# A change to a kernel

A Trainium2 kernel in Tile. Each change is traced through the code before it is run; then its result is given, and at the end why.

## The kernel

This version passes the check below. Parts that the changes do not touch are left out, as marked.

~~~python
from contextlib import ExitStack
import concourse.bass as bass
import concourse.tile as tile
from concourse import mybir
from concourse.masks import make_identity
from concourse._compat import with_exitstack
F32 = mybir.dt.float32
BF16 = mybir.dt.bfloat16
I32 = mybir.dt.int32
AF = mybir.ActivationFunctionType
OP = mybir.AluOpType
AX = mybir.AxisListType
PSUM = bass.MemoryType.PSUM
# ... lines 14 to 19 stand in the diff
    ctx: ExitStack,
    tc: tile.TileContext,
    x: bass.AP,
    src: bass.AP,
    dst: bass.AP,
    g0_W0: bass.AP,
    g0_b0: bass.AP,
    g0_W1: bass.AP,
    g0_b1: bass.AP,
    g0_W2: bass.AP,
    g0_b2: bass.AP,
    f0_gate_w: bass.AP,
    f0_gate_b: bass.AP,
    f0_w1: bass.AP,
    f0_b1: bass.AP,
    f0_w2: bass.AP,
    f0_b2: bass.AP,
    f0_gamma: bass.AP,
    f0_beta: bass.AP,
    g1_W: bass.AP,
    g1_Wl: bass.AP,
    g1_Wr: bass.AP,
    g1_b: bass.AP,
    f1_gate_w: bass.AP,
    f1_gate_b: bass.AP,
    f1_w1: bass.AP,
    f1_b1: bass.AP,
    f1_w2: bass.AP,
    f1_b2: bass.AP,
    out: bass.AP,
):
    nc = tc.nc
    N, D = x.shape
    (NE,) = src.shape
    NT = -(-N // P)
    NP = NT * P
    LAST = N - (NT - 1) * P
    DC = D // P
    EC = -(-NE // P)
    NBATCH = -(-EC // CB)
    ECP = NBATCH * CB
    BLK = [(s, min(512, NP - s)) for s in range(0, NP, 512)]
    KG = 5
    assert NT % KG == 0 and LAST < P and D == 256
    assert (NP + 1) * NP + CB * P < 1 << 24
# ... lines 65 to 83 stand in the diff
        t = pool.tile([P, n], F32, name=name)
# ... lines 85 to 113 stand in the diff
        nc.sync.dma_start(X[:, t0:t0 + 8, :],
                          x[t0 * P:(t0 + 8) * P, :].rearrange("(t p) d -> p t d", p=P))
    nc.sync.dma_start(X[:LAST, NT - 1, :], x[(NT - 1) * P:N, :])
    gconst = tc.tile_pool(name="gconst", bufs=1)
    gc = gconst.__enter__()
    gw, gb = [], []
    for i, (w, b) in enumerate(((g0_W0, g0_b0), (g0_W1, g0_b1), (g0_W2, g0_b2))):
        wt = gc.tile([P, DC, D], F32, name=f"g0w{i}")
# ... lines 122 to 127 stand in the diff
            tc.add_manual_dep(d.ins, e.ins.name, mybir.DependencyInfo(
                mybir.DependencyClass.Sync, mybir.DependencyReason.DATA), reason="cnt is written")
    with tc.tile_pool(name="edges", bufs=1) as ed, \
            tc.tile_pool(name="ework", bufs=2) as ew, \
            tc.tile_pool(name="ps_key", bufs=2, space=PSUM) as ps_key, \
            tc.tile_pool(name="ps_deg", bufs=1, space=PSUM) as ps_deg:
        idx_i = ed.tile([P, 2, ECP], I32, name="idx_i")
        nc.gpsimd.memset(idx_i, NP - 1)
        full = NE // EC
        for s, v in enumerate((src, dst)):
            nc.sync.dma_start(idx_i[:full, s, :EC],
                              v[0:full * EC].rearrange("(p c) -> p c", c=EC))
            if NE > full * EC:
                nc.sync.dma_start(idx_i[full:full + 1, s, :NE - full * EC],
                                  v[full * EC:NE].rearrange("(p c) -> p c", p=1))
        zero = ed.tile([P, NP], F32, name="zero")
        nc.vector.memset(zero, 0.0)
        wrote[:] = [nc.scalar.dma_start(
            cnt[k * P:(k + KG) * P, :].rearrange("(k p) n -> p k n", p=P),
            zero[:, None, :].to_broadcast([P, KG, NP])) for k in range(0, NT, KG)]
        wrote.append(nc.scalar.dma_start(cnt[NP:NP + 1, :], zero[0:1, :]))
        idx_f = ed.tile([P, 2, ECP], F32, name="idx_f")
        nc.vector.tensor_copy(idx_f, idx_i)
        key = ed.tile([P, ECP], F32, name="key")
        nc.vector.scalar_tensor_tensor(key, idx_f[:, 0, :], float(NP), idx_f[:, 1, :],
                                       op0=OP.mult, op1=OP.add)
        lo_i = ed.tile([P, 2, ECP], I32, name="lo_i")
        hi_i = ed.tile([P, 2, ECP], I32, name="hi_i")
        nc.vector.tensor_single_scalar(lo_i, idx_i, P - 1, op=OP.bitwise_and)
        nc.vector.tensor_single_scalar(hi_i, idx_i, 7, op=OP.logical_shift_right)
        lo = ed.tile([P, 2, ECP], BF16, name="lo")
        hi = ed.tile([P, 2, ECP], BF16, name="hi")
        nc.vector.tensor_copy(lo, lo_i)
        nc.vector.tensor_copy(hi, hi_i)
        io_i = ed.tile([P, P], I32, name="io_i")
        nc.gpsimd.iota(io_i, pattern=[[1, P]], base=0, channel_multiplier=0)
        io_b = ed.tile([P, P], BF16, name="io_b")
        nc.vector.tensor_copy(io_b, io_i)
        BIG = 2 * CB * P
        wt_i = ed.tile([P, (2 * CB - 1) * P], I32, name="wt_i")
        nc.gpsimd.iota(wt_i, pattern=[[1, (2 * CB - 1) * P]], base=-(CB - 1) * P,
                       channel_multiplier=-1)
        weight = ed.tile([P, (2 * CB - 1) * P], F32, name="weight")
        nc.vector.tensor_scalar(weight, wt_i, 0.0, float(1 - BIG), op0=OP.is_lt, op1=OP.mult)
        nc.vector.tensor_scalar(weight, weight, float(BIG), None, op0=OP.add)
        dump_i = ed.tile([P, CB], I32, name="dump_i")
        nc.gpsimd.iota(dump_i, pattern=[[P, CB]], base=DUMP, channel_multiplier=1)
# ... lines 175 to 177 left out
        for b in range(NBATCH):
            c0 = b * CB
            krow = ps_key.tile([P, CB, P], F32, name="krow")
            for c in range(CB):
                nc.tensor.transpose(krow[:, c, :], key[:, c0 + c:c0 + c + 1].to_broadcast([P, P]), ident)
            s = ew.tile([P, CB], F32, name="eqs")
            for c in range(CB):
                junk = ew.tile([P, CB * P], BF16, name="junk")
                w0 = (CB - 1 - c) * P
                nc.vector.scalar_tensor_tensor(
                    junk, krow.rearrange("p c q -> p (c q)"), key[:, c0 + c:c0 + c + 1],
                    weight[:, w0:w0 + CB * P], op0=OP.is_equal, op1=OP.mult, accum_out=s[:, c:c + 1])
            s_i = ew.tile([P, CB], I32, name="s_i")
            nc.vector.tensor_copy(s_i, s)
            nc.vector.tensor_single_scalar(s_i, s_i, BIG - 1, op=OP.bitwise_and)
            again = ew.tile([P, CB], F32, name="again")
            nc.vector.tensor_scalar(again, s_i, 1.0, None, op0=OP.min)
            n_eq = ew.tile([P, CB], F32, name="n_eq", bufs=3)
            nc.vector.tensor_scalar(n_eq, s, 1.0 / BIG, None, op0=OP.mult)
            off = ew.tile([P, CB], F32, name="off")
            nc.vector.tensor_sub(off, dump, key[:, c0:c0 + CB])
            nc.vector.tensor_mul(off, off, again)
            at = ew.tile([P, CB], I32, name="at", bufs=3)
            nc.vector.tensor_tensor(at, off, key[:, c0:c0 + CB], op=OP.add)
            sent = []
            for c in range(CB):
                d = nc.gpsimd.indirect_dma_start(
                    out=cnt_flat, out_offset=bass.IndirectOffsetOnAxis(ap=at[:, c:c + 1], axis=0),
                    in_=n_eq[:, c:c + 1], in_offset=None, compute_op=OP.add)
                for e in sent:
                    tc.declare_no_dep(d.ins, e.ins, reason="edges of a batch go to different places")
                behind(d)
                sent.append(d)
            wrote[:] = sent
            for s in range(2):
                oh_lo = ew.tile([P, CB, P], BF16, name="oh_lo")
                nc.vector.tensor_tensor(
                    oh_lo, io_b[:, None, :].to_broadcast([P, CB, P]),
                    lo[:, s, c0:c0 + CB][:, :, None].to_broadcast([P, CB, P]), op=OP.is_equal)
                oh_hi = ew.tile([P, CB, NT], BF16, name="oh_hi")
                nc.vector.tensor_tensor(
                    oh_hi, io_b[:, None, :NT].to_broadcast([P, CB, NT]),
                    hi[:, s, c0:c0 + CB][:, :, None].to_broadcast([P, CB, NT]), op=OP.is_equal)
                for c in range(CB):
                    nc.tensor.matmul(deg[s], oh_lo[:, c, :], oh_hi[:, c, :],
                                     start=(b == 0 and c == 0),
                                     stop=(b == NBATCH - 1 and c == CB - 1))
        for s, n in enumerate((ns, nd)):
# ... lines 226 to 248 stand in the diff
                            nc.tensor.matmul(agg[f][:, :w], hin[:, kg + k, f * P:(f + 1) * P], a[:, k, :],
                                             start=(kg + k == 0), stop=(kg + k == NT - 1))
                aT = gp.tile([P, DC, 512], F32, name="aT")
                nc.vector.tensor_copy(aT[:, 0, :w], agg[0][:, :w])
                nc.scalar.copy(aT[:, 1, :w], agg[1][:, :w])
                for u in range(w // P):
                    t = s0 // P + u
                    po = ps_gout.tile([P, D], F32, name="gout")
                    for f in range(DC):
                        nc.tensor.matmul(po, aT[:, f, u * P:(u + 1) * P], gw[layer][:, f, :],
                                         start=(f == 0), stop=(f == DC - 1))
                    y = gp.tile([P, D], F32, name="gy", bufs=3)
# ... lines 261 to 269 stand in the diff
            pt = ps.tile([P, DC, P], F32, name="misc", tag="misc", bufs=2)
            for f in range(DC):
                nc.tensor.transpose(pt[:, f, :], H[:, t, f * P:(f + 1) * P], ident)
            if t % 2:
# ... lines 274 to 396 stand in the diff
        nc.sync.dma_start(wlr[0:NH, :], g1_Wl)
        nc.sync.dma_start(wlr[NH:2 * NH, :], g1_Wr)
        flat = HA.rearrange("p t d -> p (t d)")
        xT = flat[:OD, 0:NP]
        xa = flat[:, NP:NP + NT * (OD + 1)].rearrange("p (t o) -> p t o", o=OD + 1)
        er = g1.tile([P, NT, NH], F32, name="er")
        er02 = g1.tile([P, NT, NH], F32, name="er02")
        wlrT = g1.tile([OD, 2 * NH], F32, name="wlrT")
        wlb = g1.tile([OD, NH, P], F32, name="wlb")
        with tc.tile_pool(name="ps_pre", bufs=2, space=PSUM) as ps:
            transposed(HA, ps)
            pw = ps.tile([OD, 2 * NH], F32, name="pw", bufs=1)
            nc.tensor.transpose(pw, wlr, ident[:2 * NH, :2 * NH])
            nc.vector.tensor_copy(wlrT, pw)
            nc.vector.tensor_copy(wlb, wlrT[:, 0:NH, None].to_broadcast([OD, NH, P]))
            nc.vector.memset(xa[:, :, OD:OD + 1], 1.0)
            for s0, w in BLK:
                px = ps.tile([OD, 512], F32, name="px")
                for f in range(DC):
                    nc.tensor.matmul(px[:, :w], wg[:, f, :], hT[:, f, s0:s0 + w],
                                     start=(f == 0), stop=(f == DC - 1))
                nc.scalar.copy(xT[:, s0:s0 + w], px[:, :w])
            pe = ps.tile([P, NT, NH], F32, name="pe", bufs=1)
            for t in range(NT):
                px = ps.tile([P, OD], F32, name="px", tag="px")
                for f in range(DC):
                    nc.tensor.matmul(px, hT[:, f, t * P:(t + 1) * P], wg[:, f, :],
                                     start=(f == 0), stop=(f == DC - 1))
                nc.vector.tensor_copy(xa[:, t, 0:OD], px)
                nc.tensor.matmul(pe[:, t, :], xT[:, t * P:(t + 1) * P], wlrT[:, NH:2 * NH],
                                 start=True, stop=True)
            nc.vector.tensor_copy(er, pe)
            nc.vector.tensor_scalar(er02, er, 0.2, None, op0=OP.mult)
# ... lines 430 to 435 stand in the diff
                for h in range(NH):
                    pl = ps_gm.tile([P, 512], F32, name="pl", tag="gm")
                    nc.tensor.matmul(pl[:, :w], wlb[:, h, :], xT[:, s0:s0 + w], start=True, stop=True)
# ... lines 439 to 445 stand in the diff
                        pc = ps_cnt.tile([P, w], F32, name="pc", tag="pc")
                        for i in range(ns_):
                            nc.tensor.transpose(pc[:, i * P:(i + 1) * P], a[:, i, k * P:(k + 1) * P], ident)
                        e1 = gp.tile([P, NH, w], F32, name="e1", tag="e1", bufs=3)
                        e2 = gp.tile([P, NH, w], F32, name="e2", tag="e2")
                        for h in range(NH):
                            nc.scalar.activation(e1[:, h, :], elb[:, h, :], AF.Exp, bias=er[:, t, h:h + 1])
                            nc.scalar.activation(e2[:, h, :], elb[:, h, :], AF.Exp,
                                                 bias=er02[:, t, h:h + 1], scale=0.2)
                        nc.vector.tensor_tensor(e1, e1, e2, op=OP.max)
                        nc.vector.scalar_tensor_tensor(e1, e1, FLT_MAX, pc[:, None, :].to_broadcast([P, NH, w]),
                                                       op0=OP.min, op1=OP.mult)
                        for h in range(NH):
                            nc.tensor.matmul(att[h][:, :w], xa[:, t, :], e1[:, h, :],
                                             start=(t == 0), stop=(t == NT - 1))
                oT = gp.tile([OD + 1, NH, 512], F32, name="oT", bufs=1)
                for h in range(NH):
                    if h % 2:
                        nc.vector.tensor_copy(oT[:, h, :w], att[h][:, :w])
                    else:
                        nc.scalar.copy(oT[:, h, :w], att[h][:, :w])
                for i in range(ns_):
                    t = s0 // P + i
                    po = ps_gm.tile([P, NH, OD + 1], F32, name="po", tag="gm")
                    for h in range(NH):
                        nc.tensor.transpose(po[:, h, :], oT[:, h, i * P:(i + 1) * P],
                                            ident[:OD + 1, :OD + 1])
                    rs = gp.tile([P, NH], F32, name="rs")
                    nc.vector.tensor_scalar(rs, po[:, :, OD], 1e-12, None, op0=OP.max)
                    nc.vector.reciprocal(rs, rs)
                    g = gp.tile([P, NH, OD], F32, name="g")
                    nc.vector.tensor_tensor(g, po[:, :, 0:OD], rs[:, :, None].to_broadcast([P, NH, OD]),
                                            op=OP.mult)
                    nc.vector.tensor_tensor(g, g, gbias[:, None, :].to_broadcast([P, NH, OD]), op=OP.add)
                    gm = gp.tile([P, NH, OD], F32, name="gmin")
                    nc.vector.tensor_scalar(gm, g, 0.0, None, op0=OP.min)
                    nc.scalar.activation(gm, gm, AF.Exp)
# ... lines 483 to 510 stand in the diff
        'L1_ffn_gate_w', 'L1_ffn_gate_b', 'L1_ffn_W1', 'L1_ffn_b1', 'L1_ffn_W2', 'L1_ffn_b2']
def kernel(**inputs):
    import numpy as _np
    import concourse.bacc as _bacc
    from concourse.bass_utils import run_bass_kernel_spmd as _run
    nc = _bacc.Bacc("TRN2", target_bir_lowering=False, num_devices=1)
    arrays, args = {}, []
    for name in _INS:
        a = _np.ascontiguousarray(inputs[name])
        arrays[f"in_{name}_dram"] = a
        args.append(nc.dram_tensor(f"in_{name}_dram", a.shape, mybir.dt.from_np(a.dtype), kind="ExternalInput").ap())
    args.append(nc.dram_tensor("out_0_dram", tuple(inputs["x"].shape), F32, kind="ExternalOutput").ap())
    with tile.TileContext(nc) as tc:
        kernel_body(tc, *args)
    r = _run(nc, [arrays], core_ids=[0])
    return r.results[0]["out_0_dram"]
~~~

## The check

Each version is built for the chip and then run in the instruction-level simulator with its race detector on. The run must end, and the outputs must be finite and agree with the reference within bounds. A version can fail by a data race, a semaphore race, a deadlock, NaN or inf, wrong values, a read of memory that it has not written, or a refusal by the build. The simulator fills memory that was never written with NaN and refuses most reads of bytes that still belong to an earlier tile. Tile gives a tile its slot at its first write; tiles of one tag take their slots in the order in which the code first writes them, while other ready work may be reordered; a deadlock over slots is found when the kernel is built.

## Change 1, to the kernel above

~~~diff
--- before.py
+++ after.py
@@ -14,6 +14,7 @@
 DRAM = bass.MemoryType.DRAM
 P = 128
 CB = 8
+DM = 264
 FLT_MAX = 3.4028234663852886e38
 @with_exitstack
 def kernel_body(
@@ -65,19 +66,18 @@
     consts = ctx.enter_context(tc.tile_pool(name="consts", bufs=1))
     state = ctx.enter_context(tc.tile_pool(name="state", bufs=1))
     small = ctx.enter_context(tc.tile_pool(name="small", bufs=2))
-    loads = ctx.enter_context(tc.tile_pool(name="loads", bufs=4))
-    wpool = ctx.enter_context(tc.tile_pool(name="wpool", bufs=2))
     dram = ctx.enter_context(tc.tile_pool(name="dram", bufs=1, space=DRAM))
     cnt = dram.tile([NP + 1, NP], F32, name="cnt")
     cnt_flat = cnt.rearrange("r (c u) -> (r c) u", u=1)
     DUMP = NP * NP
+    assert NT * P == NP and DM > D + 4
     ident = consts.tile([P, P], F32, name="ident")
     make_identity(nc, ident)
     X = state.tile([P, NT, D], F32, name="X")
-    HA = state.tile([P, NT, D], F32, name="HA")
-    HB = state.tile([P, NT * D], F32, name="HB")
-    HBn = HB.rearrange("p (t d) -> p t d", d=D)
-    hT = HB.rearrange("p (c n) -> p c n", c=DC)
+    HA = state.tile([P, NT, DM], F32, name="HA")
+    HB = state.tile([P, NT * DM], F32, name="HB")
+    HBn = HB.rearrange("p (t d) -> p t d", d=DM)
+    hT = HB[:, :DC * NP].rearrange("p (c n) -> p c n", c=DC)
     ns = consts.tile([P, NT], F32, name="ns")
     nd = consts.tile([P, NT], F32, name="nd")
     def row_bcast(v, n, name, pool=consts):
@@ -85,29 +85,29 @@
         nc.sync.dma_start(t, bass.AP(tensor=v.tensor, offset=v.offset, ap=[[0, P], [1, n]]))
         return t
     def rsqrt(o, v, n):
-        s = small.tile([P, n], F32, name="rs_s")
+        s = small.tile([P, n], F32, name="rs_s", tag="rs_s")
         nc.scalar.activation(s, v, AF.Sqrt)
-        r = small.tile([P, n], F32, name="rs_r")
+        r = small.tile([P, n], F32, name="rs_r", tag="rs_r")
         nc.vector.reciprocal(r, s)
-        q = small.tile([P, n], F32, name="rs_q")
+        q = small.tile([P, n], F32, name="rs_q", tag="rs_q")
         nc.vector.tensor_mul(q, r, r)
         nc.vector.tensor_mul(q, q, v)
         nc.vector.tensor_scalar(q, q, -0.5, 1.5, op0=OP.mult, op1=OP.add)
         nc.vector.tensor_mul(o, r, q)
-    def moments(S):
-        mv = small.tile([P, NT, 2], F32, name="mv")
-        for t in range(NT):
+    def moments(S, t0=0, n=NT):
+        mv = small.tile([P, n, 2], F32, name="mv", tag="mv")
+        for i in range(n):
             st = small.tile([P, 6], F32, name="bnst", bufs=3)
-            nc.vector.bn_stats(st, S[:, t, :])
-            nc.vector.bn_aggr(mv[:, t, :], st)
-        v = small.tile([P, NT], F32, name="ve")
+            nc.vector.bn_stats(st, S[:, t0 + i, :D])
+            nc.vector.bn_aggr(mv[:, i, :], st)
+        v = small.tile([P, n], F32, name="ve", tag="ve")
         nc.vector.tensor_scalar(v, mv[:, :, 1], 1e-5, None, op0=OP.add)
-        r = small.tile([P, NT], F32, name="rstd")
-        rsqrt(r, v, NT)
+        r = small.tile([P, n], F32, name="rstd", tag="rstd")
+        rsqrt(r, v, n)
         return mv, r
-    def normalise(o, S, mv, r):
-        for t in range(NT):
-            nc.vector.tensor_scalar(o[:, t, :], S[:, t, :], mv[:, t, 0:1], r[:, t:t + 1],
+    def normalise(o, S, mv, r, t0=0, n=NT):
+        for i in range(n):
+            nc.vector.tensor_scalar(o[:, t0 + i, :D], S[:, t0 + i, :D], mv[:, i, 0:1], r[:, i:i + 1],
                                     op0=OP.subtract, op1=OP.mult)
     nc.vector.memset(X[:, NT - 1, :], 0.0)
     for t0 in range(0, NT - 1, 8):
@@ -122,6 +122,263 @@
         nc.sync.dma_start(wt, w.rearrange("(c p) f -> p c f", p=P))
         gw.append(wt)
         gb.append(row_bcast(b, D, f"g0b{i}", gc))
+    iota_i = consts.tile([P, P], I32, name="iota_i")
+    nc.gpsimd.iota(iota_i, pattern=[[1, P]], base=0, channel_multiplier=0)
+    iota_r = consts.tile([P, P], F32, name="iota_r")
+    nc.vector.tensor_copy(iota_r, iota_i)
+    part_i = consts.tile([P, 1], I32, name="part_i")
+    nc.gpsimd.iota(part_i, pattern=[[1, 1]], base=0, channel_multiplier=1)
+    part = consts.tile([P, 1], F32, name="part")
+    nc.vector.tensor_copy(part, part_i)
+    before = consts.tile([P, P], BF16, name="before")
+    nc.vector.tensor_scalar(before, iota_r, part, None, op0=OP.is_gt)
+    ones = consts.tile([P, P], BF16, name="ones")
+    nc.vector.memset(ones, 1.0)
+    ones_f = consts.tile([P, P], F32, name="ones_f")
+    nc.vector.memset(ones_f, 1.0)
+    part_b = consts.tile([P, P], F32, name="part_b")
+    nc.vector.tensor_copy(part_b, part.to_broadcast([P, P]))
+    real = consts.tile([P, 1], F32, name="real")
+    nc.vector.tensor_scalar(real, part, float(LAST), None, op0=OP.is_lt)
+    unreal = consts.tile([P, 1], F32, name="unreal")
+    nc.vector.tensor_scalar(unreal, part, float(LAST), None, op0=OP.is_ge)
+    tok2 = consts.tile([P, NT], F32, name="tok2")
+    nc.vector.tensor_scalar(tok2, iota_r[:, :NT], 2.0 * P, None, op0=OP.mult)
+    nc.vector.scalar_tensor_tensor(tok2, part.to_broadcast([P, NT]), 2.0, tok2, op0=OP.mult, op1=OP.add)
+    blank = consts.tile([P, DM], F32, name="blank")
+    nc.vector.memset(blank, 0.0)
+    nc.vector.tensor_scalar(blank[:, D:D + 1], part, float(2 * NP), None, op0=OP.add)
+    nc.vector.memset(blank[:, D + 1:D + 2], -1.0)
+    nc.vector.memset(blank[:, D + 4:D + 5], 1.0)
+    class Router:
+        def __init__(self, name, gate_w, gate_b, E, softmax, pool):
+            self.name, self.E, self.softmax = name, E, softmax
+            self.Q = E * NT + 3
+            self.TT = -(-2 * N // P) + E
+            self.rows = dram.tile([self.Q * P, DM], F32, name=f"rows_{name}")
+            self.res = dram.tile([2 * NP + self.TT * P, D], F32, name=f"res_{name}")
+            self.fills = []
+            v = self.rows.rearrange("(q p) m -> p q m", p=P)
+            for q in range(0, self.Q, 25):
+                n = min(25, self.Q - q)
+                self.fills.append(nc.scalar.dma_start(v[:, q:q + n, :],
+                                                      blank[:, None, :].to_broadcast([P, n, DM])))
+            self.sent = []
+            self.gwt = pool.tile([P, DC, E], F32, name=f"gw_{name}")
+            nc.sync.dma_start(self.gwt, gate_w.rearrange("(c p) e -> p c e", p=P))
+            self.gbt = row_bcast(gate_b, E, f"gb_{name}", pool)
+            self.cw = pool.tile([P, NT, E], F32, name=f"cw_{name}")
+            self.seen = pool.tile([P, NT + 1, E], BF16, name=f"seen_{name}")
+            nc.vector.memset(self.seen[:, 0, :], 0.0)
+            self.at0 = pool.tile([P, E], F32, name=f"at0_{name}")
+            nc.vector.tensor_scalar(self.at0, iota_r[:, :E], float(NP), None, op0=OP.mult)
+            self.neg = pool.tile([P, E], F32, name=f"neg_{name}")
+            nc.vector.tensor_scalar(self.neg, iota_r[:, :E], float(-E), None, op0=OP.add)
+        def route(self, H, t0, U, work, psum):
+            E, nm = self.E, self.name
+            def wt(name, shape, dt=F32):
+                return work.tile(shape, dt, name=f"{name}_{nm}", tag=f"{name}_{nm}")
+            def bc(v):
+                return v[:, :, None].to_broadcast([P, U, E])
+            hb = wt("hb", [P, DC, U * P])
+            for u in range(U):
+                pt = psum([P, DC, P])
+                for f in range(DC):
+                    nc.tensor.transpose(pt[:, f, :], H[:, t0 + u, f * P:(f + 1) * P], ident)
+                nc.scalar.copy(hb[:, :, u * P:(u + 1) * P], pt)
+            pg = psum([P, U, E])
+            for u in range(U):
+                for f in range(DC):
+                    nc.tensor.matmul(pg[:, u, :], hb[:, f, u * P:(u + 1) * P], self.gwt[:, f, :],
+                                     start=(f == 0), stop=(f == DC - 1))
+            lg = wt("lg", [P, U, E])
+            nc.vector.tensor_tensor(lg, pg, self.gbt[:, None, :].to_broadcast([P, U, E]), op=OP.add)
+            if self.softmax:
+                m = wt("lmax", [P, U])
+                nc.vector.tensor_reduce(m, lg, axis=AX.X, op=OP.max)
+                nc.vector.tensor_tensor(lg, lg, bc(m), op=OP.subtract)
+                nc.scalar.activation(lg, lg, AF.Exp)
+                sm = wt("lsum", [P, U])
+                nc.vector.tensor_reduce(sm, lg, axis=AX.X, op=OP.add)
+                nc.vector.reciprocal(sm, sm)
+                nc.vector.tensor_tensor(lg, lg, bc(sm), op=OP.mult)
+            nb = self.neg[:, None, :].to_broadcast([P, U, E])
+            hots, tops, firsts = [], [], []
+            cur = lg
+            for i in range(2):
+                m = wt(f"top{i}", [P, U])
+                nc.vector.tensor_reduce(m, cur, axis=AX.X, op=OP.max)
+                eq = wt(f"eq{i}", [P, U, E])
+                nc.vector.tensor_tensor(eq, cur, bc(m), op=OP.is_equal)
+                nc.vector.tensor_tensor(eq, eq, nb, op=OP.mult)
+                first = wt(f"first{i}", [P, U])
+                nc.vector.tensor_reduce(first, eq, axis=AX.X, op=OP.min)
+                oh = wt(f"oh{i}", [P, U, E])
+                nc.vector.tensor_tensor(oh, nb, bc(first), op=OP.is_equal)
+                hots.append(oh)
+                tops.append(m)
+                firsts.append(first)
+                if i == 0:
+                    rest = wt("rest", [P, U, E])
+                    nc.vector.scalar_tensor_tensor(rest, oh, -2.0 if self.softmax else -3e38, lg,
+                                                   op0=OP.mult, op1=OP.add)
+                    cur = rest
+            meta = H[:, t0:t0 + U, D:DM]
+            nc.vector.tensor_copy(meta[:, :, 0], tok2[:, t0:t0 + U])
+            nc.vector.tensor_scalar(meta[:, :, 1], firsts[1], float(E), None, op0=OP.add)
+            if self.softmax:
+                nc.vector.tensor_copy(meta[:, :, 2], tops[0])
+                nc.vector.tensor_copy(meta[:, :, 3], tops[1])
+            else:
+                ex = wt("ex", [P, U])
+                nc.vector.tensor_sub(ex, tops[1], tops[0])
+                nc.scalar.activation(ex, ex, AF.Exp)
+                p1 = wt("p1", [P, U])
+                nc.vector.tensor_scalar(p1, ex, 1.0, None, op0=OP.add)
+                nc.vector.reciprocal(meta[:, :, 2], p1)
+                nc.vector.tensor_mul(meta[:, :, 3], ex, meta[:, :, 2])
+            nc.vector.memset(meta[:, :, 4:], 0.0)
+            cw = self.cw[:, t0:t0 + U, :]
+            w2 = wt("w2", [P, U, E])
+            nc.vector.tensor_tensor(cw, hots[0], bc(meta[:, :, 2]), op=OP.mult)
+            nc.vector.tensor_tensor(w2, hots[1], bc(meta[:, :, 3]), op=OP.mult)
+            nc.vector.tensor_tensor(cw, cw, w2, op=OP.add)
+            both = wt("both", [P, U, E], BF16)
+            nc.vector.tensor_tensor(both, hots[0], hots[1], op=OP.add)
+            end = t0 + U == NT
+            if end:
+                nc.vector.tensor_scalar(both[:, U - 1, :], both[:, U - 1, :], real, None, op0=OP.mult)
+            for u in range(U):
+                nc.vector.tensor_tensor(self.seen[:, t0 + u + 1, :], self.seen[:, t0 + u, :], both[:, u, :],
+                                        op=OP.add)
+            pr = psum([P, U, E])
+            nc.tensor.matmul(pr, before, both, start=True, stop=False)
+            nc.tensor.matmul(pr, ones, self.seen[:, t0:t0 + U, :], start=False, stop=True)
+            row = wt("row", [P, U, E])
+            nc.vector.tensor_tensor(row, pr, self.at0[:, None, :].to_broadcast([P, U, E]), op=OP.add)
+            for i in range(2):
+                at = wt(f"at{i}", [P, U])
+                nc.vector.tensor_tensor(hots[i], hots[i], row, op=OP.mult)
+                nc.vector.tensor_reduce(at, hots[i], axis=AX.X, op=OP.add)
+                if end:
+                    off = wt(f"off{i}", [P, 1])
+                    nc.vector.tensor_scalar(off, part, float((E * NT + i) * P), unreal, op0=OP.add, op1=OP.mult)
+                    nc.vector.scalar_tensor_tensor(at[:, U - 1:U], at[:, U - 1:U], real, off,
+                                                   op0=OP.mult, op1=OP.add)
+                at_i = wt(f"at_i{i}", [P, U], I32)
+                nc.vector.tensor_copy(at_i, at)
+                for u in range(U):
+                    d = nc.gpsimd.indirect_dma_start(
+                        out=self.rows, out_offset=bass.IndirectOffsetOnAxis(ap=at_i[:, u:u + 1], axis=0),
+                        in_=H[:, t0 + u, :], in_offset=None)
+                    for e in self.sent:
+                        tc.declare_no_dep(d.ins, e.ins, reason="every token has rows of its own")
+                    self.sent.append(d)
+        def plan(self, b1, pool, psum):
+            E, TT = self.E, self.TT
+            pn = psum([E + 1, 1])
+            nc.tensor.matmul(pn[:E, :], self.seen[:, NT, :], ones[:, 0:1], start=True, stop=True)
+            n_i = pool.tile([E, 1], I32, name="n_i")
+            nc.vector.tensor_copy(n_i, pn[:E, :])
+            nc.vector.tensor_single_scalar(n_i, n_i, P - 1, op=OP.add)
+            nc.vector.tensor_single_scalar(n_i, n_i, 7, op=OP.logical_shift_right)
+            tiles = pool.tile([E, 1], BF16, name="tiles")
+            nc.vector.tensor_copy(tiles, n_i)
+            ps_ = psum([E + 1, 1])
+            nc.tensor.matmul(ps_, before[:E, :E + 1], tiles, start=True, stop=True)
+            s0 = pool.tile([E + 1, 1], F32, name="s0")
+            nc.vector.tensor_copy(s0, ps_)
+            s1 = pool.tile([E + 1, 1], F32, name="s1")
+            nc.vector.memset(s1, 1e6)
+            nc.vector.tensor_tensor(s1[:E, :], s0[:E, :], tiles, op=OP.add)
+            mine = pool.tile([E + 1, TT], F32, name="mine")
+            nc.vector.tensor_scalar(mine, iota_r[:E + 1, :TT], s0, None, op0=OP.is_ge)
+            nc.vector.scalar_tensor_tensor(mine, iota_r[:E + 1, :TT], s1, mine, op0=OP.is_lt, op1=OP.mult)
+            base = pool.tile([E + 1, 1], F32, name="base")
+            nc.vector.scalar_tensor_tensor(base, part[:E + 1, :], float(NT), s0, op0=OP.mult, op1=OP.subtract)
+            place = pool.tile([E + 1, TT], F32, name="place")
+            nc.vector.scalar_tensor_tensor(place, iota_r[:E + 1, :TT], base, mine, op0=OP.add, op1=OP.mult)
+            pe = psum([P, 2, TT])
+            nc.tensor.matmul(pe[:, 0, :], part_b[:E, :], mine[:E, :], start=True, stop=True)
+            nc.tensor.matmul(pe[:, 1, :], ones_f[:E + 1, :], place, start=True, stop=True)
+            self.ebc = pool.tile([P, TT], F32, name="ebc")
+            nc.vector.tensor_copy(self.ebc, pe[:, 0, :])
+            self.where = pool.tile([1, 2, TT], I32, name="where")
+            nc.vector.tensor_copy(self.where[:, 0, :], pe[0:1, 0, :])
+            nc.vector.tensor_scalar(self.where[:, 1, :], pe[0:1, 1, :], float(self.Q - 1), None, op0=OP.min)
+            F = b1.shape[1]
+            FC = F // P
+            b1t = pool.tile([E, F], F32, name="b1t")
+            nc.sync.dma_start(b1t, b1)
+            self.b1s = pool.tile([P, FC, TT], F32, name="b1s")
+            pb = psum([P, FC, TT])
+            for c in range(FC):
+                nc.tensor.matmul(pb[:, c, :], b1t[:, c * P:(c + 1) * P], mine[:E, :], start=True, stop=True)
+            nc.vector.tensor_copy(self.b1s, pb)
+        def experts(self, w1, w2, b2, func, base, pool, psum, psy):
+            E, TT, F = self.E, self.TT, w1.shape[2]
+            FC = F // P
+            rows3 = self.rows.rearrange("(q p) m -> q p m", p=P)
+            b2t = pool.tile([E, D], F32, name="b2t")
+            nc.sync.dma_start(b2t, b2)
+            self.done = []
+            for j in range(TT):
+                e = nc.sync.value_load(self.where[0:1, 0, j:j + 1], min_val=0, max_val=E - 1)
+                q = nc.sync.value_load(self.where[0:1, 1, j:j + 1], min_val=0, max_val=self.Q - 1)
+                xs = pool.tile([P, DM], F32, name="xs", bufs=4)
+                nc.sync.dma_start(xs, rows3[bass.ds(q, 1), :, :].rearrange("o p m -> p (o m)"))
+                w1t = pool.tile([P, DC, F], F32, name="w1t", bufs=3)
+                nc.sync.dma_start(w1t, w1[bass.ds(e, 1), :, :].rearrange("o (c p) f -> p (o c) f", p=P))
+                w2t = pool.tile([P, FC, D], F32, name="w2t", bufs=3)
+                nc.sync.dma_start(w2t, w2[bass.ds(e, 1), :, :].rearrange("o (c p) d -> p (o c) d", p=P))
+                pt = psum([P, DC, P])
+                for f in range(DC):
+                    nc.tensor.transpose(pt[:, f, :], xs[:, f * P:(f + 1) * P], ident)
+                xsT = pool.tile([P, DC, P], F32, name="xsT", bufs=3)
+                nc.vector.tensor_copy(xsT, pt)
+                ph = psy([P, FC, P], "ph")
+                for c in range(FC):
+                    for f in range(DC):
+                        nc.tensor.matmul(ph[:, c, :], w1t[:, f, c * P:(c + 1) * P], xsT[:, f, :],
+                                         start=(f == 0), stop=(f == DC - 1))
+                hid = pool.tile([P, FC, P], F32, name="hid", bufs=3)
+                for c in range(FC):
+                    nc.scalar.activation(hid[:, c, :], ph[:, c, :], func, bias=self.b1s[:, c, j:j + 1])
+                py = psy([P, D], "py")
+                for c in range(FC):
+                    nc.tensor.matmul(py, hid[:, c, :], w2t[:, c, :], start=(c == 0), stop=(c == FC - 1))
+                m = [xs[:, D + i:D + i + 1] for i in range(5)]
+                ej = self.ebc[:, j:j + 1]
+                second = pool.tile([P, 1], F32, name="second", bufs=3)
+                nc.vector.tensor_scalar(second, m[1], ej, None, op0=OP.is_equal)
+                to = pool.tile([P, 1], F32, name="to", bufs=3)
+                nc.vector.scalar_tensor_tensor(to, m[4], float(P * j), m[0], op0=OP.mult, op1=OP.add)
+                to_i = pool.tile([P, 1], I32, name="to_i", bufs=3)
+                nc.vector.tensor_tensor(to_i, to, second, op=OP.add)
+                g = pool.tile([P, 1], F32, name="g", bufs=3)
+                nc.vector.tensor_scalar(g, m[1], ej, m[2], op0=OP.not_equal, op1=OP.mult)
+                nc.vector.scalar_tensor_tensor(g, second, m[3], g, op0=OP.mult, op1=OP.add)
+                y = pool.tile([P, D], F32, name="y", bufs=3)
+                nc.vector.tensor_scalar(y, py, g, None, op0=OP.mult)
+                d = nc.gpsimd.indirect_dma_start(
+                    out=self.res, out_offset=bass.IndirectOffsetOnAxis(ap=to_i, axis=0), in_=y, in_offset=None)
+                for o in self.done:
+                    tc.declare_no_dep(d.ins, o.ins, reason="every row has a place of its own")
+                self.done.append(d)
+                if j < NT:
+                    pc = psum([E, P])
+                    nc.tensor.transpose(pc, self.cw[:, j, :], ident)
+                    cT = pool.tile([E, P], F32, name="cT", bufs=3)
+                    nc.scalar.copy(cT, pc)
+                    pi = psum([P, D])
+                    nc.tensor.matmul(pi, cT, b2t, start=True, stop=True)
+                    nc.vector.tensor_tensor(base[:, j, :D], base[:, j, :D], pi, op=OP.add)
+        def results(self, base, t, pool):
+            n = LAST if t == NT - 1 else P
+            r = pool.tile([P, 2, D], F32, name="r", bufs=4)
+            nc.sync.dma_start(r[:n], self.res[2 * P * t:2 * (P * t + n), :].rearrange("(p k) d -> p k d", k=2))
+            for k in range(2):
+                nc.vector.tensor_tensor(base[:n, t, :D], base[:n, t, :D], r[:n, k, :], op=OP.add)
     wrote = []
     def behind(d):
         for e in wrote:
@@ -226,23 +483,29 @@
             g = small.tile([P, NT], F32, name="degs")
             nc.vector.tensor_scalar(g, deg[s], 1.0, None, op0=OP.max)
             rsqrt(n, g, NT)
+    R0 = Router("m0", f0_gate_w, f0_gate_b, f0_gate_w.shape[1], False, consts)
+    R1 = Router("m1", f1_gate_w, f1_gate_b, f1_gate_w.shape[1], True, consts)
     mv, r = moments(X)
     rn = small.tile([P, NT], F32, name="rn")
     nc.vector.tensor_mul(rn, r, ns)
     normalise(HA, X, mv, rn)
-    def load_cnt(ap, shape):
+    def load_cnt(loads, ap, shape):
         t = loads.tile(shape, F32, name="cload", tag="cload")
         behind(nc.sync.dma_start(t, ap))
         return t
     with tc.tile_pool(name="gcn", bufs=2) as gp, \
+            tc.tile_pool(name="gloads", bufs=4) as loads, \
             tc.tile_pool(name="ps_agg", bufs=2, space=PSUM) as ps_agg, \
-            tc.tile_pool(name="ps_gout", bufs=3, space=PSUM) as ps_gout:
+            tc.tile_pool(name="ps_gout", bufs=2, space=PSUM) as ps_gout, \
+            tc.tile_pool(name="ps_gmisc", bufs=2, space=PSUM) as ps_gmisc:
+        def misc(shape):
+            return ps_gmisc.tile(shape, F32, name="misc", tag="misc")
         for layer in range(3):
-            hin, hout = ((HA, HBn), (HBn, HA), (HA, X))[layer]
+            hin, hout = ((HA, HBn), (HBn, HA), (HA, None))[layer]
             for s0, w in BLK:
                 agg = [ps_agg.tile([P, 512], F32, name=f"agg{f}") for f in range(DC)]
                 for kg in range(0, NT, KG):
-                    a = load_cnt(cnt[kg * P:(kg + KG) * P, s0:s0 + w].rearrange("(k p) n -> p k n", p=P),
+                    a = load_cnt(loads, cnt[kg * P:(kg + KG) * P, s0:s0 + w].rearrange("(k p) n -> p k n", p=P),
                                  [P, KG, w])
                     for k in range(KG):
                         for f in range(DC):
@@ -261,9 +524,13 @@
                     nc.vector.scalar_tensor_tensor(y, po, nd[:, t:t + 1], gb[layer],
                                                    op0=OP.mult, op1=OP.add)
                     if layer < 2:
-                        nc.scalar.activation(hout[:, t, :], y, AF.Relu, scale=ns[:, t:t + 1])
+                        nc.scalar.activation(hout[:, t, :D], y, AF.Relu, scale=ns[:, t:t + 1])
                     else:
                         nc.vector.tensor_add(X[:, t, :], X[:, t, :], y)
+                if layer == 2:
+                    mv, r = moments(X, s0 // P, w // P)
+                    normalise(HBn, X, mv, r, s0 // P, w // P)
+                    R0.route(HBn, s0 // P, w // P, gp, misc)
     gconst.__exit__(None, None, None)
     def transposed(H, ps):
         for t in range(NT):
@@ -274,123 +541,31 @@
                 nc.vector.tensor_copy(hT[:, :, t * P:(t + 1) * P], pt)
             else:
                 nc.scalar.copy(hT[:, :, t * P:(t + 1) * P], pt)
-    def logits_of(gate_w, gate_b, E, pool, ps):
-        gwt = pool.tile([P, DC, E], F32, name="gate_w")
-        nc.sync.dma_start(gwt, gate_w.rearrange("(c p) e -> p c e", p=P))
-        gbt = pool.tile([P, E], F32, name="gate_b")
-        nc.sync.dma_start(gbt, bass.AP(tensor=gate_b.tensor, offset=gate_b.offset, ap=[[0, P], [1, E]]))
-        pg = ps.tile([P, NT, E], F32, name="misc", tag="misc", bufs=2)
-        for t in range(NT):
-            for f in range(DC):
-                nc.tensor.matmul(pg[:, t, :], hT[:, f, t * P:(t + 1) * P], gwt[:, f, :],
-                                 start=(f == 0), stop=(f == DC - 1))
-        lg = pool.tile([P, NT, E], F32, name="logits")
-        nc.vector.tensor_tensor(lg, pg, gbt[:, None, :].to_broadcast([P, NT, E]), op=OP.add)
-        return lg
-    def bc(v, E):
-        return v[:, :, None].to_broadcast([P, NT, E])
-    def top2(v, E, drop, pool):
-        io = pool.tile([P, E], I32, name="io_e")
-        nc.gpsimd.iota(io, pattern=[[1, E]], base=-E, channel_multiplier=0)
-        iof = pool.tile([P, E], F32, name="iof")
-        nc.vector.tensor_copy(iof, io)
-        iob = iof[:, None, :].to_broadcast([P, NT, E])
-        hots, tops = [], []
-        cur = v
-        for i in range(2):
-            m = pool.tile([P, NT], F32, name=f"top{i}")
-            nc.vector.tensor_reduce(m, cur, axis=AX.X, op=OP.max)
-            eq = pool.tile([P, NT, E], F32, name=f"eq{i}")
-            nc.vector.tensor_tensor(eq, cur, bc(m, E), op=OP.is_equal)
-            nc.vector.tensor_tensor(eq, eq, iob, op=OP.mult)
-            first = pool.tile([P, NT], F32, name=f"first{i}")
-            nc.vector.tensor_reduce(first, eq, axis=AX.X, op=OP.min)
-            oh = pool.tile([P, NT, E], F32, name=f"oh{i}")
-            nc.vector.tensor_tensor(oh, iob, bc(first, E), op=OP.is_equal)
-            hots.append(oh)
-            tops.append(m)
-            if i == 0:
-                rest = pool.tile([P, NT, E], F32, name="rest")
-                nc.vector.scalar_tensor_tensor(rest, oh, -drop, v, op0=OP.mult, op1=OP.add)
-                cur = rest
-        return hots, tops
-    def experts(w1, b1, w2, b2, func, cw, base, acc, pool, ps, done=None):
-        E, _, F = w1.shape
-        FC = F // P
-        b1r = pool.tile([E * FC, P], F32, name="b1r")
-        nc.sync.dma_start(b1r, b1.rearrange("e (c p) -> (e c) p", p=P))
-        pb = ps.tile([P, E * FC], F32, name="misc", tag="misc", bufs=2)
-        nc.tensor.transpose(pb, b1r, ident[:E * FC, :E * FC])
-        b1T = pool.tile([P, E * FC], F32, name="b1T")
-        nc.vector.tensor_copy(b1T, pb)
-        b2t = pool.tile([E, D], F32, name="b2t")
-        nc.sync.dma_start(b2t, b2)
-        for t in range(NT):
-            pc = ps.tile([E, P], F32, name="misc", tag="misc", bufs=2)
-            nc.tensor.transpose(pc, cw[:, t, :], ident)
-            cT = pool.tile([E, P], F32, name="cT", bufs=2)
-            nc.scalar.copy(cT, pc)
-            pi = ps.tile([P, D], F32, name="py", bufs=3)
-            nc.tensor.matmul(pi, cT, b2t, start=True, stop=True)
-            nc.vector.tensor_tensor(acc[:, t, :], pi, base[:, t, :], op=OP.add)
-        for e in range(E):
-            w1t = wpool.tile([P, DC, F], F32, name="w1t")
-            nc.sync.dma_start(w1t, w1[e].rearrange("(c p) f -> p c f", p=P))
-            w2t = wpool.tile([P, FC, D], F32, name="w2t")
-            nc.sync.dma_start(w2t, w2[e].rearrange("(c p) d -> p c d", p=P))
-            for s0, w in BLK:
-                hid = pool.tile([P, FC, 512], F32, name="hid", bufs=2)
-                for c in range(FC):
-                    ph = ps.tile([P, 512], F32, name="ph", bufs=3)
-                    for f in range(DC):
-                        nc.tensor.matmul(ph[:, :w], w1t[:, f, c * P:(c + 1) * P], hT[:, f, s0:s0 + w],
-                                         start=(f == 0), stop=(f == DC - 1))
-                    nc.scalar.activation(hid[:, c, :w], ph[:, :w], func,
-                                         bias=b1T[:, e * FC + c:e * FC + c + 1])
-                for u in range(w // P):
-                    t = s0 // P + u
-                    py = ps.tile([P, D], F32, name="py", bufs=3)
-                    for c in range(FC):
-                        nc.tensor.matmul(py, hid[:, c, u * P:(u + 1) * P], w2t[:, c, :],
-                                         start=(c == 0), stop=(c == FC - 1))
-                    nc.vector.scalar_tensor_tensor(acc[:, t, :], py, cw[:, t, e:e + 1], acc[:, t, :],
-                                                   op0=OP.mult, op1=OP.add)
-                    if done is not None and e == E - 1:
-                        done(t)
     gamma = row_bcast(f0_gamma, D, "gamma")
     beta = row_bcast(f0_beta, D, "beta")
-    mv, r = moments(X)
-    normalise(HA, X, mv, r)
     with tc.tile_pool(name="moe0", bufs=1) as mp, tc.tile_pool(name="ps_moe0", bufs=2, space=PSUM) as ps:
-        transposed(HA, ps)
-        E = f0_gate_w.shape[1]
-        lg = logits_of(f0_gate_w, f0_gate_b, E, mp, ps)
-        (oh1, oh2), (m1, m2) = top2(lg, E, 3e38, mp)
-        ex = mp.tile([P, NT], F32, name="ex")
-        nc.vector.tensor_sub(ex, m2, m1)
-        nc.scalar.activation(ex, ex, AF.Exp)
-        p1 = mp.tile([P, NT], F32, name="p1")
-        nc.vector.tensor_scalar(p1, ex, 1.0, None, op0=OP.add)
-        nc.vector.reciprocal(p1, p1)
-        p2 = mp.tile([P, NT], F32, name="p2")
-        nc.vector.tensor_mul(p2, ex, p1)
-        cw = mp.tile([P, NT, E], F32, name="cw")
-        nc.vector.tensor_tensor(cw, oh1, bc(p1, E), op=OP.mult)
-        nc.vector.tensor_tensor(oh2, oh2, bc(p2, E), op=OP.mult)
-        nc.vector.tensor_tensor(cw, cw, oh2, op=OP.add)
-        experts(f0_w1, f0_b1, f0_w2, f0_b2, AF.Relu, cw, HA, HA, mp, ps)
-        mv, r = moments(HA)
-        normalise(HA, HA, mv, r)
-        for t in range(NT):
-            nc.vector.tensor_mul(HA[:, t, :], HA[:, t, :], gamma)
-            nc.vector.tensor_add(HA[:, t, :], HA[:, t, :], beta)
-            nc.vector.tensor_add(X[:, t, :], X[:, t, :], HA[:, t, :])
-    mv, r = moments(X)
-    normalise(HA, X, mv, r)
+        def misc0(shape):
+            return ps.tile(shape, F32, name="misc", tag="misc", bufs=3)
+        def big0(shape, name):
+            return ps.tile(shape, F32, name=name, tag=name, bufs=2)
+        R0.plan(f0_b1, mp, misc0)
+        R0.experts(f0_w1, f0_w2, f0_b2, AF.Relu, HBn, mp, misc0, big0)
+        for t0 in range(0, NT, KG):
+            for t in range(t0, t0 + KG):
+                R0.results(HBn, t, mp)
+            mv, r = moments(HBn, t0, KG)
+            normalise(HBn, HBn, mv, r, t0, KG)
+            for t in range(t0, t0 + KG):
+                nc.vector.tensor_mul(HBn[:, t, :D], HBn[:, t, :D], gamma)
+                nc.vector.tensor_add(HBn[:, t, :D], HBn[:, t, :D], beta)
+                nc.vector.tensor_add(X[:, t, :], X[:, t, :], HBn[:, t, :D])
+            mv, r = moments(X, t0, KG)
+            normalise(HA, X, mv, r, t0, KG)
     OD = g1_W.shape[1]
     NH = g1_Wl.shape[0]
     gbias = row_bcast(g1_b, OD, "gbias")
-    with tc.tile_pool(name="gat", bufs=2) as gp, tc.tile_pool(name="gat1", bufs=1) as g1:
+    with tc.tile_pool(name="gat", bufs=2) as gp, tc.tile_pool(name="gat1", bufs=1) as g1, \
+            tc.tile_pool(name="aloads", bufs=3) as loads:
         wg = g1.tile([P, DC, OD], F32, name="wg")
         nc.sync.dma_start(wg, g1_W.rearrange("(c p) o -> p c o", p=P))
         wlr = g1.tile([2 * NH, OD], F32, name="wlr")
@@ -430,6 +605,8 @@
         with tc.tile_pool(name="ps_att", bufs=1, space=PSUM) as ps_att, \
                 tc.tile_pool(name="ps_cnt", bufs=2, space=PSUM) as ps_cnt, \
                 tc.tile_pool(name="ps_gm", bufs=2, space=PSUM) as ps_gm:
+            def gmisc(shape):
+                return ps_gm.tile(shape, F32, name="misc", tag="gm")
             for s0, w in BLK:
                 ns_ = w // P
                 elb = gp.tile([P, NH, w], F32, name="elb", tag="elb", bufs=1)
@@ -439,7 +616,7 @@
                     nc.scalar.copy(elb[:, h, :], pl[:, :w])
                 att = [ps_att.tile([OD + 1, 512], F32, name=f"att{h}") for h in range(NH)]
                 for kg in range(0, NT, KG):
-                    a = load_cnt(cnt[s0:s0 + w, kg * P:(kg + KG) * P].rearrange("(i p) n -> p i n", p=P),
+                    a = load_cnt(loads, cnt[s0:s0 + w, kg * P:(kg + KG) * P].rearrange("(i p) n -> p i n", p=P),
                                  [P, ns_, KG * P])
                     for k in range(KG):
                         t = kg + k
@@ -483,28 +660,20 @@
                     nc.vector.scalar_tensor_tensor(g, g, 0.0, gm, op0=OP.max, op1=OP.add)
                     nc.vector.scalar_tensor_tensor(X[:, t, :], g.rearrange("p h o -> p (h o)"), -1.0,
                                                    X[:, t, :], op0=OP.add, op1=OP.add)
-    mv, r = moments(X)
-    normalise(HA, X, mv, r)
+                mv, r = moments(X, s0 // P, ns_)
+                normalise(HBn, X, mv, r, s0 // P, ns_)
+                R1.route(HBn, s0 // P, ns_, gp, gmisc)
     with tc.tile_pool(name="moe1", bufs=1) as mp, tc.tile_pool(name="ps_moe1", bufs=2, space=PSUM) as ps:
-        transposed(HA, ps)
-        E = f1_gate_w.shape[1]
-        lg = logits_of(f1_gate_w, f1_gate_b, E, mp, ps)
-        m = mp.tile([P, NT], F32, name="lmax")
-        nc.vector.tensor_reduce(m, lg, axis=AX.X, op=OP.max)
-        nc.vector.tensor_tensor(lg, lg, bc(m, E), op=OP.subtract)
-        nc.scalar.activation(lg, lg, AF.Exp)
-        sm = mp.tile([P, NT], F32, name="lsum")
-        nc.vector.tensor_reduce(sm, lg, axis=AX.X, op=OP.add)
-        nc.vector.reciprocal(sm, sm)
-        nc.vector.tensor_tensor(lg, lg, bc(sm, E), op=OP.mult)
-        (oh1, oh2), _ = top2(lg, E, 2.0, mp)
-        cw = mp.tile([P, NT, E], F32, name="cw")
-        nc.vector.tensor_tensor(cw, oh1, oh2, op=OP.add)
-        nc.vector.tensor_tensor(cw, cw, lg, op=OP.mult)
-        def store(t):
+        def misc1(shape):
+            return ps.tile(shape, F32, name="misc", tag="misc", bufs=3)
+        def big1(shape, name):
+            return ps.tile(shape, F32, name=name, tag=name, bufs=2)
+        R1.plan(f1_b1, mp, misc1)
+        R1.experts(f1_w1, f1_w2, f1_b2, AF.Gelu, X, mp, misc1, big1)
+        for t in range(NT):
+            R1.results(X, t, mp)
             n = LAST if t == NT - 1 else P
             nc.sync.dma_start(out[t * P:t * P + n, :], X[:n, t, :])
-        experts(f1_w1, f1_b1, f1_w2, f1_b2, AF.Gelu, cw, X, X, mp, ps, store)
 _INS = ['x', 'src', 'dst', 'L0_gnn_W0', 'L0_gnn_b0', 'L0_gnn_W1', 'L0_gnn_b1', 'L0_gnn_W2', 'L0_gnn_b2',
         'L0_ffn_gate_w', 'L0_ffn_gate_b', 'L0_ffn_w1', 'L0_ffn_b1', 'L0_ffn_w2', 'L0_ffn_b2',
         'L0_ffn_gamma', 'L0_ffn_beta', 'L1_gnn_W', 'L1_gnn_Wl', 'L1_gnn_Wr', 'L1_gnn_b',
~~~

### Trace

1. The diff in order.
 - `DM = 264`. Pools `loads` and `wpool` leave the outer scope. `HA`, `HB` and `HBn` get row pitch 264, and `hT` becomes a prefix of `HB`.
 - `moments` and `normalise` take a tile range; `rsqrt` and `moments` get explicit tags.
 - New constants: `before`, `ones`, `part_b`, `real`, `tok2`, `blank` and others.
 - Class `Router`: DRAM tiles `rows` and `res`, scatters, register-indexed loads, and a results read.
 - GCN: pool `gloads`, PSUM `ps_gmisc`, routing per block in layer 2.
 - The dense MoE code goes; moe0, GAT and moe1 use routers.

2. Shapes. X is loaded eight tiles at a time up to NT-1, NT is a multiple of 5, and NP is below 4096. This gives NT = 25, NP = 3200, and `BLK` with six widths of 512 and one of 128. `HB` has 25*264 = 6600 columns and `hT` needs 2*3200 = 6400, so it fits. `flat[:, NP:NP + NT * (OD + 1)]` starts at 3200; with OD = 64 it ends at 4825, inside 6600.

3. PSUM. GCN: `agg0` and `agg1` with 2 bufs make 4 banks, `gout` 2, `misc` 2, total 8. moe: `misc` 3, `ph` 2, `py` 2, total 7 if FC is at most 4; F is not printed. In GAT the new `misc` shares tag `gm`, so no bank is added. Is `ph` harmed by its FC starts in one bank? Each start clears bits, not data, and group c has ended before c+1 starts. In `pr` the `ones` matmul accumulates over exactly the region that `before` started. Both are sound.

4. SBUF. HA and HB grow by 1600 bytes. The shared `loads` (4 x 10240) becomes 4 in GCN and 3 in GAT, and `wpool` is gone. `hb` adds 2 x 4096. The growth is offset.

5. First writes. Does the scatter `in_=H[:, t0 + u, :]` read unwritten columns 256 to 263? `meta` columns 0, 1, 2 and 3 are written in both branches, and `nc.vector.memset(meta[:, :, 4:], 0.0)` writes 4 to 7. Every column is written before the scatter.

6. Operands. `seen`, `both`, `before`, `ones` and `tiles` are bf16 holding counts up to 25, which are exact. Matmul pairs have matching dtypes. GpSimd gets iota and DMA, never PSUM. The pointer scalars `ej` and `m[2]` share fp32, as the Trainium skill requires of two pointer scalars in one VectorE instruction.

7. Ranking. `before[p, j]` is 1 for j > p, so `pr` counts earlier tokens of the same tile plus all earlier tiles through `seen`. Trip t0=0 uses `seen[:, 0:4]`, trip t0=12 uses 12:16, and the last uses `seen[:, 24:25]`, with pad rows zeroed by `real` first. Row = e*NP + rank. Each real token gets two distinct rows.

8. Pad rows of tile 24, p >= LAST. `off` is (p + (E*NT+i)*P), so choice 0 goes to row tile E*NT and choice 1 to E*NT+1, same partition. Both copies carry the same `H` row, hence the same `meta`: m0 = tok2, m1 = second expert, m4 = 0.

9. Plan. Expert e owns tiles from s0[e] to s1[e]. Row E of `mine` takes j >= total, with place E*NT + j - total capped at Q-1 = E*NT+2. So surplus trip j = total loads tile E*NT, j = total+1 loads E*NT+1, and later ones load the blank tile. `mine[:E]` is zero there, so ej = 0 on both.

10. Destinations. For a real token, `second` is 0 in its first expert's tile and 1 in its second's: rows 2*tok and 2*tok+1, distinct. For a blank row, 2*NP + P*j + p, distinct by j. For a pad row, `to` = 0*P*j + 2*tok and `second` = (m1 == 0), identical on both surplus trips. Thus scatters j = total and j = total+1 write the same rows of `res` for every p >= LAST.

11. Is that pair ordered? The two are declared free: `tc.declare_no_dep(d.ins, o.ins, reason="every row has a place of its own")`. `y` and `to_i` have 3 bufs, so trip j+3 waits for j, but j+1 uses another slot. Both DMAs issue from GpSimd, and the Trainium skill says that two DMAs on one queue are not ordered in their writes without a completion wait. Nothing closes this. The values are equal (same row, same weights, same ej), and rows from 2N up are not read by `results`, so numbers would survive; only a race remains.

12. Does a surplus of two occur? TT = ceil(2N/P) + E, while total is the sum of ceil(n_e/P), about half a tile above n_e/P per expert. The surplus is near E/2, so with four or more experts two surplus trips are likely in at least one of the two layers.

13. Fill and read ordering on `rows`. `self.fills` is stored and never used; no `behind` appears for `rows` or `res`, whereas `cnt` names every outstanding scatter to each reader. Does the load `xs` wait for all scatters, given each declared free of earlier ones? If the tracker keeps only the newest covering writer, the load may wait on the last scatter alone. The printed lines do not show how the tracker handles it. The same doubt stands for the `res` loads. It points the same way.

14. Slots in moe: `misc` trips take pt, pc, pi with 3 bufs, each freed by a copy or add; `xs` 4, `w1t` 3. No circular wait. `value_load` bounds match E-1 and the cap Q-1.

15. Values. Bases match the removed code: normalised h in layer 0, X in layer 1. `results` adds both rows for n real partitions; pad rows of `HBn` stay finite.

16. Weighing. Arithmetic, shapes and space hold. The firmest fault is the unordered pair of pad-row writes into `res`, followed by the missing explicit waits around `rows` and `res`. Detection depends on how the race check views indirect writes, so some chance of a pass remains. The forecast is a data race in DRAM.

Verdict before the run: it fails with a data race (chance of passing: 40 in 100).

### Result

The version failed with a data race.

~~~text
RaceCondition: Single-core race (core 0)
WRITE(res_m0_4419) without proper synchronization with prior op WRITE(res_m0_4419) that updates DMASW3_49 to 1008, but this WRITE only waited on DMASW3_49 >= 992. Both are SDMA packets (numbered per (queue, engine) ring, over the whole run, in the order their producers registered them): prior is packet #499 on SWDGE queue 0 (qPoolDynamic) engine 5; current is packet #500 on SWDGE queue 0 (qPoolDynamic) engine 5: same ring (engine 5), but no packet from #499 up to (not including) #500 carries DMB or WB, and a bit on the later packet itself orders nothing before it. Remedy: DMB or WB on the earl [cut]
Prior Instruction I-11150 :  PL DMACopy wait:S[DVE_49]>=1989 out=[dt.float32@res_m0_4419_set:[[256, 14720], [1, 256]]] in=[dt.float32@y_11146_set:[[256, 128], [1, 256]], dt.int32@to_i_11141_set:[[1, 128], [1, 1]], R[Pool_last_index_11148]] queue=qPoolDynamic mode=Copy oob_is_err=True cce_op=AluOpType.bypass single_packet=False ant_dge_precooked=False  update:S[DMASW3_49]+=16
Current Instruction I-11212 :  PL DMACopy wait:S[DVE_49]>=1995 out=[dt.float32@res_m0_4419_set:[[256, 14720], [1, 256]]] in=[dt.float32@y_11208_set:[[256, 128], [1, 256]], dt.int32@to_i_11203_set:[[1, 128], [1, 1]], R[Pool_last_index_11210]] queue=qPoolDynamic mode=Copy oob_is_err=True cce_op=AluOpType.bypass single_packet=False ant_dge_precooked=False  update:S[DMASW4_49]+=16
~~~

## Trying a fix

Steps 10 and 11 found it: I-11150 and I-11212, packets #499 and #500 on ring 5, are two neighbouring scatters into `res_m0_4419`, declared independent, with 992 awaited where 1008 was needed. Pad rows need the blank rows' meta, hence places distinct by trip, for both routers.

~~~diff
--- before.py
+++ after.py
@@ -239,4 +239,8 @@
                 nc.vector.tensor_mul(meta[:, :, 3], ex, meta[:, :, 2])
             nc.vector.memset(meta[:, :, 4:], 0.0)
+            if t0 + U == NT:
+                pad = meta[:, U - 1, :]
+                nc.vector.tensor_scalar(pad, pad, real, None, op0=OP.mult)
+                nc.vector.scalar_tensor_tensor(pad, blank[:, D:DM], unreal, pad, op0=OP.mult, op1=OP.add)
             cw = self.cw[:, t0:t0 + U, :]
             w2 = wt("w2", [P, U, E])
~~~

Pad rows now carry m0 = 2*NP + p, m1 = -1 and m4 = 1, so `second` is 0 and each trip writes 2*NP + P*j + p, inside the 14720 rows. Real rows keep their meta; the pad rows of `cw` become 0, which is finite. No tile or bank is added. The remaining risk is step 13: the `res` reads may lack waits on early scatters, although the `rows` reads apparently got past the detector. A pass is likelier than not. Chance of passing: 80 in 100.

The patched version passed the check.

The pass shows that the overlap named in the message is gone and that the check finds no second fault behind it; the patched version was not run on a chip. It cures the fault: pad rows get destinations of their own in both routers, while the scatters stay declared independent and no wait is added. It gives up nothing of the change, at the price of two small VectorE instructions per router.

## Why change 1 failed

Deciding rule: within one ring a later write is not ordered behind an earlier write by its place in the ring alone. The Trainium skill's page on DMA asks for a wait for completion, and the message, which found the count awaited too low, also found no barrier bit between the two packets. Before the change nothing needed it here: the dense code scattered no expert results.

By the code only the checker objects to this pair: both trips use expert 0 and the same inputs, so the bytes are equal, and `results` reads only `[:n]`, n = LAST, in the last tile. The patch therefore changes no row of the output; what it removes is the double write that made the declared independence false.

The trace in hindsight. The forecast before the first run was right, by the real cause. Step 11 decided it, resting on steps 8 to 10.

Recount: 14720 - 2*3200 = 8320 = 65*128, so NT = 25 fits and TT = 65. With LAST between 1 and 127, ceil(2N/P) is 49 or 50, so E is 16 or 15, well above the four of step 12.

Step 13's doubt about fills and reads of `rows` and `res` is not what was reported. The patched version keeps those lines and passes, so the check accepts them; that settles nothing for a chip. OD = 64 in step 2 and FC of at most 4 in step 3 rest on unprinted shapes.

To carry over. When scatters are declared independent because every row has its own place, compute the destinations of padding rows and of surplus trips too, and check that no two scatters with nothing else to order them yield the same index. Copies of one row loaded by two trips, as here, are one way in which that happens.
